# A change to a kernel

A Trainium2 kernel in Tile. Each change is traced through the code before it is run; then its result is given, and at the end why.

## The inputs

From the reference program:

~~~python
kernel_name = 'mk_macaron_d1_jaxref_r8_0da64a'
_drawn_inputs = setup_inputs
def setup_inputs(seed: int=0):
    np.random.seed(seed)
    _w = jnp.asarray
    def _L0_attn_setup():
        import jax, jax.numpy as jnp
        import numpy as np
        BATCH, SEQ, D_EMBED, N_HEADS, D_HEAD = (1, 256, 128, 16, 64)
        MASK_VAL = 10000000000.0
        key = jax.random.key(seed)
        ks = jax.random.split(key, 5)
        s = 1.0 / np.sqrt(D_EMBED).astype(np.float32)
        return {'x': jax.random.normal(ks[0], (BATCH, SEQ, D_EMBED), jnp.float32), 'W_Q': jax.random.normal(ks[1], (N_HEADS, D_HEAD, D_EMBED), jnp.float32) * s, 'W_K': jax.random.normal(ks[2], (N_HEADS, D_HEAD, D_EMBED), jnp.float32) * s, 'W_V': jax.random.normal(ks[3], (N_HEADS, D_HEAD, D_EMBED), jnp.float32) * s, 'W_O': jax.random.normal(ks[4], (N_HEADS, D_EMBED, D_HEAD), jnp.float32) * s}
    _L0_attn_in = _L0_attn_setup()
    def _L0_ffn_setup():
        import jax, jax.numpy as jnp
        import numpy as np
        NEG_INF = jnp.float32(-1000000000.0)
        def _router(x, Wr, br, top_k=2):
            logits = jnp.einsum('bsd,de->bse', x, Wr) + br
            _, top_idx = jax.lax.top_k(logits, top_k)
            num_experts = logits.shape[-1]
            mask = jnp.any(top_idx[..., None] == jnp.arange(num_experts), axis=-2)
            sparse_logits = jnp.where(mask, logits, NEG_INF)
            weights = jax.nn.softmax(sparse_logits, axis=-1)
            return (weights, top_idx, mask)
        key = jax.random.key(seed)
        ks = jax.random.split(key, 8)
        B, S, D, E, H = (4, 256, 128, 8, 512)
        sd = 1.0 / np.sqrt(D)
        sh = 1.0 / np.sqrt(H)
        x = jax.random.normal(ks[0], (B, S, D), dtype=jnp.float32)
        Wr = jax.random.normal(ks[1], (D, E), dtype=jnp.float32) * sd
        br = jnp.zeros((E,), dtype=jnp.float32)
        W1 = jax.random.normal(ks[2], (E, D, H), dtype=jnp.float32) * sd
        b1 = jnp.zeros((E, H), dtype=jnp.float32)
        W2 = jax.random.normal(ks[3], (E, H, D), dtype=jnp.float32) * sh
        b2 = jnp.zeros((E, D), dtype=jnp.float32)
        return {'x': x, 'Wr': Wr, 'br': br, 'W1': W1, 'b1': b1, 'W2': W2, 'b2': b2}
    _L0_ffn_in = _L0_ffn_setup()
    _d = {'L0_attn_x': _L0_attn_in['x'], 'L0_attn_W_Q': _L0_attn_in['W_Q'], 'L0_attn_W_K': _L0_attn_in['W_K'], 'L0_attn_W_V': _L0_attn_in['W_V'], 'L0_attn_W_O': _L0_attn_in['W_O'], 'L0_ffn_Wr': _L0_ffn_in['Wr'], 'L0_ffn_br': _L0_ffn_in['br'], 'L0_ffn_W1': _L0_ffn_in['W1'], 'L0_ffn_b1': _L0_ffn_in['b1'], 'L0_ffn_W2': _L0_ffn_in['W2'], 'L0_ffn_b2': _L0_ffn_in['b2']}
    _x0 = _d['L0_attn_x']
    _d['L0_attn_x'] = jax.random.normal(jax.random.fold_in(jax.random.key(seed), 1), (8, 512, 128), dtype=_x0.dtype)
    del _x0
    return _d
def setup_inputs(seed=0):
    import zlib
    import numpy as np
    out = dict(_drawn_inputs(seed))
    spreads = {'L0_ffn_br': (0.0, 0.1), 'L0_ffn_b1': (0.0, 0.1), 'L0_ffn_b2': (0.0, 0.1)}
    factors = {}
    for name, (base, spread) in spreads.items():
        noise = np.random.default_rng([zlib.crc32(name.encode()), seed]).standard_normal(out[name].shape)
        drawn = base * np.exp(spread * noise) if base else spread * noise
        out[name] = jnp.asarray(drawn.astype(out[name].dtype))
    for name, factor in factors.items():
        out[name] = (out[name] * factor).astype(out[name].dtype)
    return out
~~~

## The kernel

This version passes the check below. Parts that the changes do not touch are left out, as marked.

~~~python
from contextlib import ExitStack, contextmanager, nullcontext
import concourse.bass as bass
import concourse.tile as tile
from concourse import bass_isa, mybir
from concourse._compat import with_exitstack
F32 = mybir.dt.float32
F16 = mybir.dt.float16
BF = mybir.dt.bfloat16
I32 = mybir.dt.int32
AF = mybir.ActivationFunctionType
ALU = mybir.AluOpType
AX = mybir.AxisListType
PSUM = bass.MemoryType.PSUM
DRAM = bass.MemoryType.DRAM
NB, SEQ, D = 8, 512, 128
NH, DH = 16, 64
NE, HID = 8, 512
TS = SEQ // 128
WCOLS = 4 * HID
EPS = 1e-5
NEG = -1e9
PSC = 2.0 ** 14
LIFT = 14 * 0.6931471805599453
PAIRS = ((0, 0), (1, 0), (0, 1))
FIRST, LAST = 0, NB - 1
FFN1 = [[1, 2], [3, 4, 5, 6, 7]]
FFN2 = [[0, 1, 2], [3, 4], [5, 6]]
ROOM = {"a": [[1, 2], [0, 1, 2], [5, 6]], "b": [[3, 4, 5, 6, 7], [3, 4]]}
AHEAD = 4
def drain(steps):
    for _ in steps:
        pass
class Kernel:
    def __init__(self, ctx, tc, a):
        self.ctx, self.tc, self.nc, self.a = ctx, tc, tc.nc, a
        self.groups = self.turn = 0
        self.wdma = []
        self.pool_gate = None
        self.queued = {}
        self.pulse = []
    def pool(self, name, bufs, **kw):
        return self.ctx.enter_context(self.tc.tile_pool(name=name, bufs=bufs, **kw))
    def constants(self):
        nc = self.nc
        c = self.pool("const", 1)
        self.c = c
        self.lift = c.tile([128, 2], F32, name="lift")
        nc.vector.memset(self.lift[:, 0:1], 2.0 ** 3)
        nc.vector.memset(self.lift[:, 1:2], 2.0 ** 12)
        self.zero = c.tile([128, 2 * D], F16, name="zero")
        nc.vector.memset(self.zero, 0.0)
        maskf = c.tile([128, 128], F32, name="maskf")
# ... lines 53 to 57 left out
        self.mask = c.tile([128, 512], BF, name="mask")
        nc.vector.memset(self.mask, 0.0)
        nc.vector.tensor_copy(self.mask[:, 384:], maskf)
        low = c.tile([128, 128], F32, name="low")
# ... lines 62 to 66 left out
        self.lowb = c.tile([128, 128], BF, name="lowb")
        nc.vector.tensor_copy(self.lowb, low)
        self.onesb = c.tile([128, 128], BF, name="onesb")
        nc.vector.memset(self.onesb, 1.0)
        self.center = c.tile([128, 128], F32, name="center")
# ... lines 72 to 76 left out
        self.onesp = c.tile([1, 128], F32, name="onesp")
        nc.vector.memset(self.onesp, 1.0 / D)
        self.r8 = c.tile([128, NE], F32, name="r8")
        for e in range(NE):
            nc.vector.memset(self.r8[:, e : e + 1], float(NE - e))
        self.tri = c.tile([128, NE, NE], F32, name="tri")
        nc.vector.memset(self.tri, 0.0)
        self.tri128 = c.tile([128, NE, NE], F32, name="tri128")
# ... lines 85 to 89 left out
        ji = c.tile([24, 64], I32, name="ji")
        nc.gpsimd.iota(ji, pattern=[[1, 64]], base=0, channel_multiplier=0)
        self.jf = c.tile([24, 64], F32, name="jf")
        nc.vector.tensor_copy(self.jf, ji)
        pi = c.tile([24, 1], I32, name="pi")
        nc.gpsimd.iota(pi, pattern=[[0, 1]], base=0, channel_multiplier=1)
        self.later = c.tile([24, 2], F32, name="later")
# ... lines 97 to 101 left out
        self.pf = c.tile([24, 1], F32, name="pf")
        nc.vector.tensor_copy(self.pf, pi)
        nc.vector.tensor_scalar(pi, pi, NE - 2, None, ALU.bitwise_and)
        pe = c.tile([24, 1], F32, name="pe")
        nc.vector.tensor_copy(pe, pi)
        self.pair = c.tile([24, NE // 2], F32, name="pair")
# ... lines 108 to 111 left out
        self.one_hot = c.tile([3 * NE, NE], BF, name="one_hot")
        nc.vector.tensor_scalar(self.one_hot, self.jf[:, 0:NE], self.pf, None, ALU.is_equal)
        self.pick = c.tile([3 * NE, NE], BF, name="pick")
# ... lines 115 to 117 left out
    def warm_up(self):
        ps = self.mtile([128, 2 * D], "ps_0")
        for _ in range(20):
            self.nc.tensor.matmul(ps, lhsT=self.zero[:, 0:D], rhs=self.zero, start=True, stop=True)
    def pools(self):
        self.small = self.pool("small", 4)
        self.mid = self.pool("mid", 2)
        self.xp = self.pool("x", 5)
        self.rowp = self.pool("rows", 7)
        self.pm = self.pool("pm", 2, space=PSUM)
        self.psS = self.pool("psS", 2, space=PSUM)
        self.psH = self.pool("psH", 1, space=PSUM)
        self.psZ = self.pool("psZ", 1, space=PSUM)
        self.pyf = self.pool("pyf", 1, space=PSUM)
        self.routep = self.pool("routep", 1)
        self.top = self.pool("top", 1)
        self.bx = self.pool("bx", 2)
        self.bw = self.pool("bw", 5)
        self.bh = self.pool("bh", 4)
        self.by = self.pool("by", 2)
        self.gp = self.pool("gp", 3)
        self.dram = self.pool("dram", 1, space=DRAM)
        self.x = {}
        self.x2d = self.dram.tile([NB, 128, TS, D], F32, name="x2d")
        self.A = self.c.tile([128, 2, NH, D], F16, name="A")
        self.wv = self.c.tile([128, 2, NH * DH], F16, name="wvs")
        self.wo = self.c.tile([128, 2, 8, D], F16, name="wos")
        self.room = {
            k: self.dram.tile([max(8 * len(p) + NE - 1 for p in v) * 128, 2 * D], F16, name="xs" + k)
            for k, v in ROOM.items()
        }
    def mtile(self, shape, name):
        return self.pm.tile(shape, F32, name=name, tag="m")
    def rtile(self, shape, name):
        if self.wide:
            return self.mtile(shape, name)
        return self.htile(shape, name)
    def htile(self, shape, name):
        self.turn ^= 1
        return self.psH.tile(shape, F32, name=name, tag=f"h{self.turn}")
    def all_max(self, cols, name):
        ar = self.c.tile([128, cols.shape[1]], F32, name=name + "ar")
        self.nc.gpsimd.partition_all_reduce(ar, cols, 128, bass_isa.ReduceOp.max)
        return ar
    def powers(self, m, p, r):
        nc = self.nc
        nc.vector.tensor_scalar(m, m, 2.0 ** -100, None, ALU.max)
        nc.vector.tensor_scalar(
            p.bitcast(I32), m.bitcast(I32), 0x7F800000, None, ALU.bitwise_and
        )
        nc.vector.reciprocal(r, p)
    def split(self, hi, lo, w, scale):
        nc = self.nc
        nc.scalar.activation(hi, w, AF.Copy, scale=scale)
        nc.vector.scalar_tensor_tensor(lo, w, scale, hi, ALU.mult, ALU.subtract)
    def load_x(self, b, again=False):
        t = self.xp.tile([128, TS, D], F32, name="x")
        src = self.x2d[b] if again else self.a["x"][b].rearrange("(t p) d -> p t d", p=128)
        self.nc.sync.dma_start(out=t, in_=src)
        self.x[b] = t
    def load_weights(self, st):
        nc, a = self.nc, self.a
        w = {}
        w["wr"] = st.tile([128, NE], F32, name="wr")
        w["br"] = st.tile([1, NE], F32, name="br")
        w["b1"] = st.tile([3 * NE, HID], F32, name="b1")
        w["b2"] = st.tile([3 * NE, D], F32, name="b2")
        nc.sync.dma_start(out=w["wr"], in_=a["Wr"])
        nc.sync.dma_start(out=w["br"], in_=a["br"])
        nc.sync.dma_start(out=w["b1"], in_=a["b1"].unsqueeze(0).to_broadcast([3, NE, HID]))
        nc.sync.dma_start(out=w["b2"], in_=a["b2"].unsqueeze(0).to_broadcast([3, NE, D]))
        w["w1"] = [st.tile([128, 2, HID], F32, name=f"w1{g}", tag=f"w1{g}") for g in range(4)]
        w["w2"] = [st.tile([128, 2, 4, D], F32, name=f"w2{g}") for g in range(4)]
        self.load_pair(w, 0)
        return w
    def load_pair(self, w, g):
        nc, a, e = self.nc, self.a, slice(2 * g, 2 * g + 2)
        nc.sync.dma_start(out=w["w1"][g], in_=a["W1"][e].rearrange("e d h -> d e h"))
        nc.sync.dma_start(
            out=w["w2"][g], in_=a["W2"][e].rearrange("e (q p) d -> p e q d", p=128)
        )
    def load_more_weights(self, st, w):
        nc, a = self.nc, self.a
        w["wq"] = st.tile([DH, NH, D], F32, name="wq")
        w["wk"] = st.tile([DH, NH, D], F32, name="wk")
        nc.sync.dma_start(out=w["wq"], in_=a["WQ"].rearrange("a h e -> h a e"))
        nc.sync.dma_start(out=w["wk"], in_=a["WK"].rearrange("a h e -> h a e"))
    def load_last_weights(self, st, w):
        nc, a = self.nc, self.a
        w["wv"] = st.tile([128, NH * DH], F32, name="wv", tag="w10")
        w["wo"] = st.tile([128, 8, D], F32, name="wo", tag="w11")
        nc.sync.dma_start(out=w["wv"], in_=a["WV"])
        nc.sync.dma_start(out=w["wo"], in_=a["WO"].rearrange("(g p) e -> p g e", p=128))
    def maximum(self, out, src):
        self.nc.vector.tensor_reduce(out, src, AX.X, ALU.max, apply_absolute_value=True)
    def third(self, k, parts, w):
        nc = self.nc
        nc.scalar.copy(parts, w)
        if k < 2:
            nc.vector.scalar_tensor_tensor(
                w, parts, self.later[:, k : k + 1], w, ALU.mult, ALU.add
            )
    def bound(self, out, junk, w):
        return self.nc.scalar.activation(junk, w, AF.Abs, accum_out=out).ins
    def first_steps(self, st, w, ends):
        nc, c = self.nc, self.c
        self.wd = self.dram.tile([NE, 128, WCOLS], F16, name="wd")
        w["st"] = [st.tile([128, 2, WCOLS], F16, name=f"wst{g}") for g in range(4)]
        w["b1s"] = st.tile([3 * NE, HID], BF, name="b1s")
        w["b1m"] = st.tile([128, 1], F32, name="b1m")
        w["hot"] = [c.tile([3 * NE, 2], BF, name=f"hot{g}") for g in range(4)]
        self.b2 = c.tile([3 * NE, D], BF, name="b2s")
        self.u_y = c.tile([128, 4], F32, name="u_y")
        s_y = c.tile([128, 4], F32, name="s_y")
# ... lines 232 to 242 left out
        mx = st.tile([128, 2], F32, name="mxr")
# ... lines 244 to 248 left out
        p = c.tile([128, 1], F32, name="p_r")
        s = c.tile([128, 1], F32, name="s_r")
        self.powers(m[:, 0:1], p, s)
        nc.vector.tensor_scalar(s, s, 2.0 ** 5, None, ALU.mult)
        self.u_r = c.tile([128, 1], F32, name="u_r")
        nc.vector.tensor_scalar(self.u_r, p, 2.0 ** -7, None, ALU.mult)
        self.wr = c.tile([128, 2, NE], F16, name="wrs")
        self.split(self.wr[:, 0, :], self.wr[:, 1, :], ps, s)
    def pair_weights(self, st, w, g):
        nc, c, wst = self.nc, self.c, w["st"][g]
        mx = st.tile([128, 2], F32, name="mx", bufs=2)
# ... lines 260 to 275 left out
        p = c.tile([128, 2], F32, name=f"p_f{g}")
        s = c.tile([128, 2], F32, name=f"s_f{g}")
# ... lines 278 to 303 left out
    def pairs_done(self, w):
        nc, K = self.nc, 3 * NE
        v = self.c.tile([K, 4], F32, name="syv")
        nc.vector.tensor_tensor(v, self.pair, w["sy"][0:K, :], ALU.mult)
        self.s_y = self.c.tile([K, 1], F32, name="sye")
        nc.vector.tensor_reduce(self.s_y, v, AX.X, ALU.add)
        self.hot = self.c.tile([K, NE], BF, name="hot")
        nc.vector.tensor_scalar(self.hot, self.one_hot, self.s_y, None, ALU.mult)
    def attn_weights(self, st, w):
        nc, c = self.nc, self.c
        A = [st.tile([128, 8, D], F32, name="A32", tag=f"w1{2 + g}") for g in range(2)]
        mx = st.tile([128, 6], F32, name="mx2")
# ... lines 316 to 335 left out
        p = c.tile([128, 3], F32, name="p_a")
        r = c.tile([128, 3], F32, name="r_a")
        self.powers(ar[:, 0:3], p, r)
        self.rho = c.tile([128, 1], F32, name="rho")
        nc.vector.tensor_scalar(self.rho, p[:, 2:3], 2.0 ** -10, 1.0, ALU.mult, ALU.max)
        rr = c.tile([128, 1], F32, name="rr")
        nc.vector.reciprocal(rr, self.rho)
        s = c.tile([128, 3], F32, name="s_a")
# ... lines 344 to 346 left out
        self.u_a = c.tile([128, 1], F32, name="u_a")
        nc.vector.tensor_scalar(self.u_a, p[:, 2:3], 2.0 ** -8, rr, ALU.mult, ALU.mult)
        nc.vector.tensor_scalar(self.u_a, self.u_a, rr, None, ALU.mult)
        self.u_o = c.tile([128, 1], F32, name="u_o")
# ... lines 351 to 364 left out
    def stats(self, seqs, shift):
        nc, g = self.nc, self.nc.gpsimd
        n = TS * len(seqs)
        with self.tc.high_priority(offset=1500) if self.urgent else nullcontext():
            st = self.small.tile([128, n, 6], F32, name=f"bst{n}", bufs=3 if n == TS else 1)
            mv = self.small.tile([128, n, 2], F32, name=f"bmv{n}", bufs=3 if n == TS else 1)
            for i, b in enumerate(seqs):
                for t in range(TS):
                    nc.vector.bn_stats(st[:, TS * i + t, :], self.x[b][:, t, :])
            for t in range(n):
                nc.vector.bn_aggr(mv[:, t, :], st[:, t, :])
            v, r, t2 = (
                self.small.tile([128, n], F32, name=f"{k}{n}", bufs=3 if n == TS else 1)
                for k in ("lnv", "lnr", "lnt")
            )
            g = nc.vector if self.early else g
            g.tensor_scalar(v, mv[:, :, 1], EPS, None, ALU.add)
            g.tensor_scalar(
                r.bitcast(I32), v.bitcast(I32), -0.5, float(0x5F3759DF), ALU.mult, ALU.add
            )
            for _ in range(3):
                g.tensor_tensor(t2, r, r, ALU.mult)
                g.tensor_tensor(t2, t2, v, ALU.mult)
                g.tensor_scalar(t2, t2, -0.5, 1.5, ALU.mult, ALU.add)
                g.tensor_tensor(r, r, t2, ALU.mult)
            if shift:
                g.tensor_tensor(t2, v, r, ALU.mult)
                g.tensor_tensor(mv[:, :, 0], mv[:, :, 0], t2, ALU.subtract)
                g.tensor_scalar(r, r, 4.0, None, ALU.mult)
            else:
                g.tensor_tensor(r, r, self.rho.to_broadcast([128, n]), ALU.mult)
        return {
            b: (mv[:, TS * i : TS * i + TS, 0:1], r[:, TS * i : TS * i + TS])
            for i, b in enumerate(seqs)
        }
    def norm(self, b, st):
        nc, x, g = self.nc, self.x[b], self.nc.gpsimd
        mean, r = st[b]
        with self.tc.high_priority(offset=1500) if self.urgent else nullcontext():
            xn = self.mid.tile([128, TS, D], F32, name="xn")
            shape = [128, TS, D]
            if self.early:
                for t in range(TS):
# ... lines 408 to 410 left out
                    ).ins
            else:
                g.tensor_tensor(xn, x, mean.to_broadcast(shape), ALU.subtract)
                g.tensor_tensor(xn, xn, r.unsqueeze(2).to_broadcast(shape), ALU.mult)
        return xn
    def enter(self, piece, i, b, st=None):
        nc = self.nc
        xn = self.norm(b, st or self.stats([b], shift=True))
        rows = self.rowp.tile([128, TS, 2, D], F16, name="rows")
        piece["rows"].append(rows)
        nc.scalar.copy(rows[:, :, 0, :], xn)
        e = nc.vector if self.early else nc.gpsimd
        e.tensor_tensor(rows[:, :, 1, :], xn, rows[:, :, 0, :], ALU.subtract)
        xt = self.mid.tile([128, TS, 2, D], F16, name="xrt", bufs=3)
        self.last_enter = nc.sync.dma_start_transpose(
            xt.rearrange("p t l d -> p (t l) d"), rows.rearrange("p t l d -> p (t l d)")
        ).ins
        piece["xrt", i] = xt
    def logits(self, piece, i, b):
        nc, xt = self.nc, piece["xrt", i]
        ps = self.rtile([128, TS, NE], "ps_r")
        for t in range(TS):
            for k, (wl, xl) in enumerate(((0, 0), (1, 0), (0, 1))):
                nc.tensor.matmul(
                    ps[:, t, :], lhsT=xt[:, t, xl, :], rhs=self.wr[:, wl, :],
                    start=(k == 0), stop=(k == 2),
                )
        nc.vector.tensor_scalar(
            piece["logits"][:, TS * i : TS * i + TS, :], ps, self.u_r, None, ALU.mult
        )
    def open_piece(self, seqs, name):
        T = TS * len(seqs)
        nblk = 2 * T + NE - 1
        lp = self.routep
        piece = {
            "seqs": seqs, "T": T, "nblk": nblk, "rows": [], "name": name,
            "logits": lp.tile([128, T, NE], F32, name="lg" + name),
            "w": lp.tile([128, T, 2], F32, name="w" + name),
            "pos": lp.tile([128, T, 2], I32, name="pos" + name),
            "eid": lp.tile([1, nblk], I32, name="eid" + name),
            "sel": lp.tile([3 * NE, nblk], BF, name="sel" + name),
            "xs": self.room[next(k for k in ROOM if seqs in ROOM[k])][0 : nblk * 128, :],
            "ys": self.dram.tile([nblk * 128, D], F32, name="ys" + name),
        }
        piece["send"], piece["work"] = self.scatter(piece), self.blocks(piece)
        return piece
    def clear(self, k, first, last):
        r = self.room[k][first * 128 : last * 128, :].rearrange("(p r) c -> p r c", p=128)
        self.nc.sync.dma_start(
            out=r, in_=self.zero.unsqueeze(1).to_broadcast([128, last - first, 2 * D])
        )
    def behind(self, ins):
        return nullcontext() if ins is None else self.tc.issue_after(ins)
    def top_two(self, L, T):
        nc, tp = self.nc, self.top
        shape = [128, T, NE]
        r8 = self.r8.unsqueeze(1).to_broadcast(shape)
        m = [tp.tile([128, T], F32, name=f"tm{k}") for k in range(2)]
        oh = [tp.tile(shape, F32, name=f"oh{k}") for k in range(2)]
        v = tp.tile(shape, F32, name="tv")
        iv = tp.tile([128, T], F32, name="ti")
        src = L
        for k in range(2):
            nc.vector.tensor_reduce(m[k], src, AX.X, ALU.max)
            nc.vector.tensor_tensor(v, src, m[k].unsqueeze(2).to_broadcast(shape), ALU.is_equal)
            nc.vector.tensor_tensor(v, v, r8, ALU.mult)
            nc.vector.tensor_reduce(iv, v, AX.X, ALU.max)
            nc.vector.tensor_tensor(oh[k], r8, iv.unsqueeze(2).to_broadcast(shape), ALU.is_equal)
            if k == 0:
                src = tp.tile(shape, F32, name="tl2")
                nc.vector.scalar_tensor_tensor(src, oh[0], -3e38, L, ALU.mult, ALU.add)
        return m, oh, r8
    def shares(self, m, oh, T, out):
        nc, tp = self.nc, self.top
        mm = tp.tile([128, T], F32, name="mm")
        nc.vector.tensor_scalar(mm, m[0], NEG, None, ALU.max)
        ex = tp.tile([128, 3, T], F32, name="ex")
        nc.vector.tensor_tensor(ex[:, 0, :], m[0], mm, ALU.subtract)
# ... lines 489 to 491 left out
        den = tp.tile([128, T], F32, name="tden")
# ... lines 493 to 499 left out
        v = tp.tile([128, T, NE], F32, name="tv")
        u = tp.tile([128, T], F32, name="ti")
# ... lines 502 to 509 left out
    def dense(self, b, piece, weights, hot):
# ... lines 511 to 515 left out
        share = self.top.tile(shape, F32, name="share")
# ... lines 517 to 521 left out
        def first(n):
            e, q = divmod(n, 4)
            w = weights(e)
            pool, tag = ((self.psS, "s"), (self.psS, "s"), (self.psZ, "z"), (self.psH, "h0"))[n % 4]
            hps = pool.tile([128, 512], F32, name="hps", tag=tag)
            for k, (wl, xl) in enumerate(PAIRS):
                nc.tensor.matmul(
                    hps, lhsT=w[:, wl * 512 + q * 128 : wl * 512 + q * 128 + 128],
                    rhs=xt[:, :, xl, :], start=(k == 0), stop=(k == 2),
                )
            h = self.bh.tile([128, 2, 512], F16, name="h")
            a = nc.scalar.activation(h[:, 0, :], hps, AF.Relu)
            d = nc.vector.scalar_tensor_tensor(
                h[:, 1, :], hps, 0.0, h[:, 0, :], ALU.max, ALU.subtract
            )
            self.pulse.append((a.ins, d.ins))
            return h
        count = 4 * NE
        h = {n: first(n) for n in range(2)}
        for n in range(count):
# ... lines 542 to 545 left out
            if q == 0:
                pool, tag = ((self.pyf, "y"), (self.psH, "h1"))[e % 2]
                y = pool.tile([128, TS, D], F32, name="yps", tag=tag)
# ... lines 549 to 561 left out
            if q == 3:
                if e % 2 == 0:
                    wt = self.top.tile([128, TS, 2], F32, name="wt", bufs=2)
# ... lines 565 to 573 left out
                else:
                    yw = self.mid.tile([128, TS, D], F32, name="xn")
# ... lines 576 to 582 left out
    def in_order(self, *engines):
        traced = self.nc.cur_bb.bb.instructions
        last = traced[-1]
        yield
        assert traced is self.nc.cur_bb.bb.instructions
        start = next(k for k in reversed(range(len(traced))) if traced[k] is last) + 1
        for i in traced[start:]:
            if i.engine not in engines:
                continue
            before = self.queued.get(i.engine)
            if before is not None:
                self.tc.add_manual_dep(
                    i, before.name,
                    mybir.DependencyInfo(
                        mybir.DependencyClass.NoSync, mybir.DependencyReason.DATA
                    ),
                    reason="in_order",
                )
            self.queued[i.engine] = i
    def dispatch(self, piece):
        nc, tc = self.nc, self.tc
        T, nblk, L = piece["T"], piece["nblk"], piece["logits"]
# ... lines 605 to 607 left out
        M = tp.tile([128, T + 1, NE], BF, name="tM")
# ... lines 609 to 619 left out
        nb = tp.tile([128, NE], F32, name="nbk")
        nc.vector.tensor_scalar(nb, ps[:, T, :], 1.0 / 128, 63.5 / 128, ALU.mult, ALU.add)
        nc.vector.tensor_scalar(nb, nb, 2.0 ** 23, -(2.0 ** 23), ALU.add, ALU.add)
        tt = tp.tile([128, NE, NE], F32, name="ttri")
        wide = nb.unsqueeze(1).to_broadcast([128, NE, NE])
        nc.vector.tensor_tensor(tt, self.tri128, wide, ALU.mult)
        base = tp.tile([128, NE], F32, name="base")
        nc.vector.tensor_reduce(base, tt, AX.X, ALU.add)
        v = tp.tile(shape, F32, name="tv")
        R = tp.tile(shape, F32, name="tl2")
        nc.vector.tensor_tensor(R, ps[:, 0:T, :], base.unsqueeze(1).to_broadcast(shape), ALU.add)
        pf = tp.tile([128, T, 2], F32, name="pf")
# ... lines 632 to 635 left out
        ti = tp.tile([128, NE, NE], F32, name="ttri2")
        nc.vector.tensor_tensor(ti, self.tri, wide, ALU.mult)
        incl = tp.tile([128, NE], F32, name="incl")
        nc.vector.tensor_reduce(incl, ti, AX.X, ALU.add)
        K = 3 * NE
        ge = tp.tile([K, nblk, NE], BF, name="ge")
# ... lines 642 to 645 left out
        ef = tp.tile([K, nblk], F32, name="ef")
# ... lines 647 to 653 left out
    def scatter(self, piece):
        nc, tc, T = self.nc, self.tc, piece["T"]
        assert len(piece["rows"]) == len(piece["seqs"])
        yield from self.dispatch(piece)
        yield
        group = f"scatter{self.groups}"
        self.groups += 1
        for t in range(T):
            for k in range(2):
                ins = nc.gpsimd.indirect_dma_start(
                    out=piece["xs"][:, :],
                    out_offset=bass.IndirectOffsetOnAxis(ap=piece["pos"][:, t, k : k + 1], axis=0),
                    in_=piece["rows"][t // TS][:, t % TS].rearrange("p l d -> p (l d)"),
                    in_offset=None,
                )
                ins = ins.ins
                tc.declare_no_dep(ins, group=group, reason="the rows written are distinct")
                tc.add_to_no_dep_group(group, ins)
            yield
    def fetch(self, piece, j):
        nc, tc = self.nc, self.tc
        nblk = piece["nblk"]
        if j >= nblk:
            return
        if j % 4 == 0:
            n = min(4, nblk - j)
            xt = self.bx.tile([128, 2, 512], F16, name="xt")
# ... lines 681 to 690 left out
        wt = self.bw.tile([128, WCOLS], F16, name="wt")
# ... lines 692 to 696 left out
    def hidden(self, piece, j):
# ... lines 698 to 700 left out
        wt, xt, c = piece["wt", j], piece["xt", j // 4], j % 4 * 128
# ... lines 702 to 710 left out
        h = self.bh.tile([128, 2, 512], F16, name="h")
# ... lines 712 to 716 left out
    def blocks(self, piece):
        nc = self.nc
        nblk = piece["nblk"]
        drain(piece["send"])
        for j in range(AHEAD):
            self.fetch(piece, j)
        self.hidden(piece, 0)
        yield
        for j in range(nblk):
            self.fetch(piece, j + AHEAD)
            self.hidden(piece, j + 1)
            yield
            if j % 4 == 0:
                yps = self.pyf.tile([128, 4, D], F32, name="yps", tag="y")
            wt, h, y = piece.pop(("wt", j)), piece.pop(("h", j)), yps[:, j % 4, :]
            nc.tensor.matmul(
                y, lhsT=piece["sel"][:, j : j + 1].to_broadcast([3 * NE, 128]), rhs=self.b2,
                start=True, stop=False,
            )
            for k, (wl, hl) in enumerate(PAIRS):
                for q in range(4):
                    w = 1024 + wl * 512 + q * 128
                    nc.tensor.matmul(
                        y, lhsT=h[:, hl, q * 128 : q * 128 + 128], rhs=wt[:, w : w + 128],
                        start=False, stop=(k == 2 and q == 3),
                    )
            if j % 4 == 3 or j == nblk - 1:
                n, g = j % 4 + 1, j - j % 4
                yo = self.by.tile([128, 4, D], F32, name="yo")
                nc.scalar.copy(yo[:, 0:n, :], yps[:, 0:n, :])
                nc.sync.dma_start(
                    out=piece["ys"][g * 128 : (g + n) * 128, :].rearrange(
                        "(j p) d -> p j d", p=128
                    ),
                    in_=yo[:, 0:n, :],
                )
            yield
    def combine(self, piece, i, b, t):
        nc, x = self.nc, self.x[b]
        drain(piece["work"])
        g = self.gp.tile([128, 2, D], F32, name="g")
# ... lines 758 to 774 left out
    def finish(self, piece, i, b):
        with self.behind(self.wdma[-1]):
            self.load_x(b, again=True)
        for t in range(TS):
            with self.behind(self.pool_gate):
                self.combine(piece, i, b, t)
            yield
        self.nc.sync.dma_start(
            out=self.a["out"][b].rearrange("(t p) d -> p t d", p=128), in_=self.x[b]
        )
    def attn_pools(self):
        self.ap = self.pool("attn", 2)
        self.vp = self.pool("vp", 2)
        self.zp1 = self.pool("zp1", 1)
        self.yp = self.pool("yp", 4)
        self.pp = self.pool("pp", 3)
        self.hp = self.pool("hp", 2)
        self.tp = self.pool("tp", 3)
    def attn_in(self, b):
        nc = self.nc
        xn = self.norm(b, self.stats([b], shift=False))
        rows = self.mid.tile([128, 2, TS, D], F16, name="arow")
        nc.scalar.copy(rows[:, 0], xn)
        e = nc.vector if self.early else nc.gpsimd
        last = e.tensor_tensor(rows[:, 1], xn, rows[:, 0], ALU.subtract)
        xt = self.ap.tile([128, 2, SEQ], F16, name="axt")
        nc.sync.dma_start_transpose(
            xt.rearrange("p l (t d) -> p (l t) d", d=128), rows.rearrange("p l t d -> p (l t d)")
        )
        return {"b": b, "xt": xt, "last": last.ins}
    def values(self, s, half, t):
        nc, xt = self.nc, s["xt"]
        if t == 0:
            V = self.vp.tile([128, TS, 2, 8, DH + 1], F16, name="V")
            self.nc.vector.memset(V[:, :, 0, :, DH], 1.0)
            self.nc.vector.memset(V[:, :, 1, :, DH], 0.0)
            s["V", half] = V
        V = s["V", half]
        ps = self.mtile([128, 512], "ps_v")
        for k, (wl, xl) in enumerate(PAIRS):
            nc.tensor.matmul(
                ps, lhsT=xt[:, xl, t * 128 : t * 128 + 128],
                rhs=self.wv[:, wl, half * 512 : half * 512 + 512],
                start=(k == 0), stop=(k == 2),
            )
        ps = ps.rearrange("p (h d) -> p h d", d=DH)
        nc.scalar.copy(V[:, t, 0, :, 0:DH], ps)
        nc.vector.tensor_tensor(V[:, t, 1, :, 0:DH], ps, V[:, t, 0, :, 0:DH], ALU.subtract)
    def project(self, s, h):
        nc, xt = self.nc, s["xt"]
        ps = self.mtile([128, 512], "ps_y")
        for k, (al, xl) in enumerate(PAIRS):
            nc.tensor.matmul(
                ps, lhsT=self.A[:, al, h, :], rhs=xt[:, xl, :], start=(k == 0), stop=(k == 2)
            )
        y = self.yp.tile([128, 2, 512], F16, name="yT")
        self.split(y[:, 0, :], y[:, 1, :], ps, self.u_a)
        s["y", h] = y
    def scores(self, s, hp, n):
        nc, xt = self.nc, s["xt"]
        if n == 0:
            for h in (2 * hp, 2 * hp + 1):
                s["P", h] = self.pp.tile([128, 1280], F32, name="P32")
# ... lines 838 to 841 left out
        ps = self.psS.tile([128, 512], F32, name="ps_s", tag="s")
# ... lines 843 to 850 left out
        for hd, i, off in bank:
            w = 128 * (i + 1)
            o = 64 * i * (i + 1)
            P = s["P", 2 * hp + hd][:, o : o + w]
            nm = self.small.tile([128, 1], F32, name="nm", bufs=8)
# ... lines 856 to 862 left out
    def lifted(self, b, h):
        return h % 2 == 1
    def split_p(self, s, h):
        nc, P = self.nc, s["P", h]
        hl = self.hp.tile([128, 2, 1280], F16, name="Phl")
# ... lines 868 to 875 left out
        pt = self.tp.tile([128, 2, 10, 128], F16, name="PT")
# ... lines 877 to 880 left out
    def mix(self, s, h):
        nc = self.nc
        PT = s.pop(("PT", h))
        half, j = divmod(h, 8)
        V = s["V", half]
        zp = self.psZ.tile([128, TS, DH + 1], F32, name="zp", tag="z")
# ... lines 887 to 895 left out
        R = self.small.tile([128, TS], F32, name="R")
        nc.vector.reciprocal(R, zp[:, :, DH])
        if j % 2 == 0:
            s["zn"] = self.mid.tile([128, TS, 2, DH], F32, name="zn")
# ... lines 900 to 903 left out
        if j == 0:
            s["zt"] = self.zp1.tile([128, TS, 2, 512], F16, name="zt")
# ... lines 906 to 912 left out
        if j == 7:
            z = self.ap.tile([128, TS, 8, 128], F16, name="zT")
# ... lines 915 to 919 left out
            s["zT", half] = z
    def attn_out(self, s, i):
        nc, b = self.nc, s["b"]
        ps = self.mtile([128, D], "ps_o")
        n = 0
        for half in range(2):
            for c in range(4):
                for wl, zl in PAIRS:
                    nc.tensor.matmul(
                        ps, lhsT=s["zT", half][:, i, zl * 4 + c, :],
                        rhs=self.wo[:, wl, half * 4 + c, :],
                        start=(n == 0), stop=(n == 23),
                    )
                    n += 1
        x = self.x[b]
        nc.vector.scalar_tensor_tensor(
            x[:, i, :], ps, self.u_o, x[:, i, :], ALU.mult, ALU.add
        )
        if i == TS - 1:
            nc.sync.dma_start(out=self.x2d[b], in_=x)
    def run(self):
# ... lines 941 to 943 left out
        self.urgent = True
        self.constants()
        self.pools()
        p1 = [self.open_piece(s, f"a{i}") for i, s in enumerate(FFN1)]
        p2 = [self.open_piece(s, f"b{i}") for i, s in enumerate(FFN2)]
        where1 = {b: (p, i) for p in p1 for i, b in enumerate(p["seqs"])}
        where2 = {b: (p, i) for p in p2 for i, b in enumerate(p["seqs"])}
        where2[LAST] = None
        logits = self.routep.tile([128, TS, NE], F32, name="lg")
        ends = {"rows": [], "logits": logits}
        with self.tc.tile_pool(name="stage", bufs=1) as st:
            PE, ACT, DVE, POOL, SP = (
                e.engine for e in (nc.tensor, nc.scalar, nc.vector, nc.gpsimd, nc.sync)
            )
            with self.in_order(PE, ACT, DVE, SP):
# ... lines 959 to 968 left out
                for k in range(3):
                    self.third(k, self.b2, w["b2"])
                next(pairs[0])
                self.logits(ends, 0, FIRST)
            self.early = False
            def weights(e):
                return w["st"][e // 2][:, e % 2]
            def hot(e):
                return w["hot"][e // 2][:, e % 2 : e % 2 + 1]
            dense = self.dense(FIRST, ends, weights, hot)
            with self.in_order(DVE), self.tc.high_priority(offset=4000):
                next(pairs[0])
                next(pairs[0])
                next(dense)
                next(pairs[1])
                next(pairs[1])
            with self.tc.high_priority(offset=3000):
                attn = self.attn_weights(st, w)
                def route():
                    p = p1[0]
                    m = self.stats(p["seqs"], shift=True)
                    yield
                    yield
                    yield
                    for i, b in enumerate(p["seqs"]):
                        self.enter(p, i, b, m)
                        yield
                    yield
                    yield
                    for i, b in enumerate(p["seqs"]):
                        self.logits(p, i, b)
                    yield
                    yield from p["send"]
                routing = route()
                plan = {}
                def at(step, *when):
                    for n in when:
                        plan.setdefault(n, []).append(step)
                at(pairs[0], 0)
                at(pairs[1], 1, 2, 3, 4)
                at(pairs[2], 3, 5, 8, 9, 10, 11)
                at(pairs[3], 12, 14, 17, 18, 19, 20)
                at(routing, 2, 3, 4, 6, 8, 12, 13, 16, 24, 26, *range(27, 32))
                at(attn, 14, 15, 16, 17, 21, 22, 23, 25, 28, 29, 30)
                for n, _ in enumerate(dense):
                    a, d = self.pulse[max(0, n - 1)]
                    with self.behind(a), self.behind(d):
                        for g in plan.get(n, []):
                            next(g, None)
                    if n == 23:
                        self.pairs_done(w)
                        with self.behind(self.last_wd):
                            self.clear("a", 0, 31)
                drain(attn)
                drain(routing)
            with self.behind(self.last_wd):
                self.clear("b", 0, 47)
        self.attn_pools()
        self.early = True
        with self.in_order(PE, ACT, DVE):
            seqs = {0: self.attn_in(0)}
        self.pool_gate = None
        for t in range(TS):
            self.values(seqs[0], 0, t)
        for h in range(2):
            self.project(seqs[0], h)
        self.early = False
        self.wide = False
        N = NB * 8
        events, paced = [], []
        def at(t, f, *args):
            events.append((t, f, args))
        def pace(gen, units, t0, t1):
            paced.append([gen, units, t0, t1, 0])
        def tick(t):
            events.sort(key=lambda e: e[0])
            while events and events[0][0] <= t:
                _, f, args = events.pop(0)
                f(*args)
            for p in paced:
                gen, units, t0, t1, done = p
                want = min(units, int(units * (t - t0) / (t1 - t0) + 1e-6))
                while p[4] < want:
                    next(gen, None)
                    p[4] += 1
        def begin(b, t):
            if t == 0:
                load(b)
            self.early = b == 1
            with self.behind(self.pool_gate):
                self.combine(*where1[b], b, t)
            if t == TS - 1:
                seqs[b] = self.attn_in(b)
                self.pool_gate = None if self.early else seqs[b]["last"]
            self.early = False
        def enter(p, i, b):
            with self.behind(self.pool_gate):
                self.enter(p, i, b)
        def load(b):
            with self.behind(self.wdma[-1]):
                self.load_x(b)
        def ffn(p, t0, t1):
            pace(p["work"], 2 * p["nblk"] + 1, t0, t1)
        def send(p, t, t0, t1):
            at(t, next, p["send"])
            pace(p["send"], p["T"] + 1, t0, t1)
        def done(p, t0, t1):
            n = len(p["seqs"])
            for i, b in enumerate(p["seqs"]):
                pace(self.finish(p, i, b), TS + 1, t0 + (t1 - t0) * i / n, t0 + (t1 - t0) * (i + 1) / n)
        p = p1[1]
        means = {}
        def measure(seqs):
            for b in seqs:
                if b > 4:
                    self.load_x(b)
            means.update(self.stats(seqs, shift=True))
        self.urgent = False
        at(0.1, measure, p["seqs"][0:2])
        at(1.0, measure, p["seqs"][2:])
        for i, b in enumerate(p["seqs"]):
            at((0.3, 0.6, 1.4, 1.7, 2.0)[i], lambda i, b: self.enter(p1[1], i, b, means), i, b)
            at((0.8, 1.1, 1.9, 2.2, 2.5)[i], self.logits, p, i, b)
        at(2.6, next, p["send"])
        at(3.2, next, p["send"])
        pace(p["send"], p["T"], 6.2, 8)
        def urge(v):
            self.urgent = v
        at(2.5, urge, True)
        ffn(p1[0], 0.3, 5.0)
        ffn(p1[1], 7.0, 21)
        for b, t0, t1 in ((1, 5.2, 6.0), (2, 9.2, 10), (3, 21.2, 21.8), (4, 24, 25), (5, 29, 31), (6, 37, 39), (7, 45, 47)):
            for t in range(TS):
                at(t0 + (t1 - t0) * t / (TS - 1), begin, b, t)
        for b in range(1, NB):
            for t in range(TS):
                at(8 * b - 0.6 + 0.35 * t, lambda b, t: self.values(seqs[b], 0, t), b, t)
        for b in range(NB - 1):
            for t in range(TS):
                at(8 * b + 9.4 + 0.8 * t, lambda b, t: self.attn_out(seqs[b], t), b, t)
            at(8 * b + 12.2, lambda b: enter(*where2[b], b), b)
            at(8 * b + 14.2, lambda b: self.logits(*where2[b], b), b)
        send(p2[0], 30.5, 31.5, 33)
        ffn(p2[0], 32.5, 47)
        done(p2[0], 47.5, 53)
        send(p2[1], 46.5, 47.5, 48.5)
        ffn(p2[1], 48.5, 60)
        done(p2[1], 60.5, 63.5)
        send(p2[2], 62.5, 63.2, 64)
        ffn(p2[2], 64, 65)
        tick(0)
        for n in range(N + 1):
            b, hp = divmod(n, 8)
            s = seqs.get(b)
            b1, hp1 = divmod(n + 1, 8)
            b0, hp0 = divmod(n - 1, 8)
            ops = []
            if n < N:
                ops.append(lambda: self.scores(s, hp, 0))
                if n + 1 < N:
                    ops.append(lambda: self.project(seqs[b1], 2 * hp1))
                ops.append(lambda: self.scores(s, hp, 1))
            if 1 <= n <= N:
                ops.append(lambda: self.mix(seqs[b0], 2 * hp0))
            if n < N:
                ops.append(lambda: self.scores(s, hp, 2))
                ops.append(lambda: self.split_p(s, 2 * hp))
                if n + 1 < N:
                    ops.append(lambda: self.project(seqs[b1], 2 * hp1 + 1))
                ops.append(lambda: self.scores(s, hp, 3))
            if 1 <= n <= N:
                ops.append(lambda: self.mix(seqs[b0], 2 * hp0 + 1))
            if n < N:
                ops.append(lambda: self.scores(s, hp, 4))
                ops.append(lambda: self.split_p(s, 2 * hp + 1))
                if hp < 4:
                    ops.append(lambda: self.values(s, 1, hp))
            for m, op in enumerate(ops):
                op()
                tick(n + (m + 1) / len(ops))
        for i, b in enumerate(p2[2]["seqs"]):
            drain(self.finish(p2[2], i, b))
        for t in range(TS):
            self.attn_out(seqs[LAST], t)
        self.early = True
        ends["rows"].clear()
        self.enter(ends, 0, LAST)
        self.logits(ends, 0, LAST)
        wts = {}
        def fetched(e):
            if e not in wts:
                wts[e] = self.bw.tile([128, WCOLS], F16, name="wt")
                with self.behind(self.wdma[-1]):
                    nc.sync.dma_start(out=wts[e], in_=self.wd[e])
            return wts[e]
        for e in range(4):
            fetched(e)
        n = 0
        final = self.dense(LAST, ends, fetched, lambda e: self.hot[:, e : e + 1])
        next(final)
        for _ in final:
            n += 1
# ... lines 1171 to 1176 left out
def macaron(ctx: ExitStack, tc: tile.TileContext, a):
    Kernel(ctx, tc, a).run()
def kernel(**inputs):
# ... lines 1180 to 1198 left out
    a = {
        k: nc.dram_tensor(k, list(v.shape), mybir.dt.from_np(v.dtype), kind="ExternalInput").ap()
        for k, v in host.items()
    }
    a["out"] = nc.dram_tensor("out", [NB, SEQ, D], F32, kind="ExternalOutput").ap()
# ... lines 1204 to 1209 left out
~~~

## The check

Each version is built for the chip and then run in the instruction-level simulator with its race detector on. The run must end, and the outputs must be finite and agree with the reference within bounds. A version can fail by a data race, a semaphore race, a deadlock, NaN or inf, wrong values, a read of memory that it has not written, or a refusal by the build. The simulator fills memory that was never written with NaN and refuses most reads of bytes that still belong to an earlier tile. Tile gives a tile its slot at its first write; tiles of one tag take their slots in the order in which the code first writes them, while other ready work may be reordered; a deadlock over slots is found when the kernel is built. The race detector takes semaphore waits and drains, with what follows from them, as order. Queue order serves between TensorE's matmuls and transposes, except in the row-tile case below; on another engine it does not order a compute instruction's write after an earlier compute instruction's read, whatever the distance. It also counts as data races, when nothing orders them, two engines on one PSUM bank and 32-partition quadrant, reads included; two matmuls from different row tiles of one tiling mode into one bank and quadrant; and two Pool instructions in which different Q7 cores both read or both write the same 16 partitions, the cores being counted from each operand's start partition. A wait on an engine's compute instruction covers its earlier compute instructions. Most reads of SBUF or PSUM bytes last written under another tensor's name are refused, padding included.

## Change 1, to the kernel above

~~~diff
--- before.py
+++ after.py
@@ -23,9 +23,9 @@
 LIFT = 14 * 0.6931471805599453
 PAIRS = ((0, 0), (1, 0), (0, 1))
 FIRST, LAST = 0, NB - 1
-FFN1 = [[1, 2], [3, 4, 5, 6, 7]]
+FFN1 = [[1, 2], [3, 4], [5, 6, 7]]
 FFN2 = [[0, 1, 2], [3, 4], [5, 6]]
-ROOM = {"a": [[1, 2], [0, 1, 2], [5, 6]], "b": [[3, 4, 5, 6, 7], [3, 4]]}
+ROOM = {"a": ["a0", "a2", "b1"], "b": ["a1", "b0", "b2"]}
 AHEAD = 4
 def drain(steps):
     for _ in steps:
@@ -122,7 +122,7 @@
     def pools(self):
         self.small = self.pool("small", 4)
         self.mid = self.pool("mid", 2)
-        self.xp = self.pool("x", 5)
+        self.xp = self.pool("x", 6)
         self.rowp = self.pool("rows", 7)
         self.pm = self.pool("pm", 2, space=PSUM)
         self.psS = self.pool("psS", 2, space=PSUM)
@@ -143,8 +143,7 @@
         self.wv = self.c.tile([128, 2, NH * DH], F16, name="wvs")
         self.wo = self.c.tile([128, 2, 8, D], F16, name="wos")
         self.room = {
-            k: self.dram.tile([max(8 * len(p) + NE - 1 for p in v) * 128, 2 * D], F16, name="xs" + k)
-            for k, v in ROOM.items()
+            k: self.dram.tile([(8 * 3 + NE - 1) * 128, 2 * D], F16, name="xs" + k) for k in ROOM
         }
     def mtile(self, shape, name):
         return self.pm.tile(shape, F32, name=name, tag="m")
@@ -449,7 +448,7 @@
             "pos": lp.tile([128, T, 2], I32, name="pos" + name),
             "eid": lp.tile([1, nblk], I32, name="eid" + name),
             "sel": lp.tile([3 * NE, nblk], BF, name="sel" + name),
-            "xs": self.room[next(k for k in ROOM if seqs in ROOM[k])][0 : nblk * 128, :],
+            "xs": self.room[next(k for k in ROOM if name in ROOM[k])][0 : nblk * 128, :],
             "ys": self.dram.tile([nblk * 128, D], F32, name="ys" + name),
         }
         piece["send"], piece["work"] = self.scatter(piece), self.blocks(piece)
@@ -1022,7 +1021,7 @@
                 drain(attn)
                 drain(routing)
             with self.behind(self.last_wd):
-                self.clear("b", 0, 47)
+                self.clear("b", 0, 31)
         self.attn_pools()
         self.early = True
         with self.in_order(PE, ACT, DVE):
@@ -1076,46 +1075,52 @@
             n = len(p["seqs"])
             for i, b in enumerate(p["seqs"]):
                 pace(self.finish(p, i, b), TS + 1, t0 + (t1 - t0) * i / n, t0 + (t1 - t0) * (i + 1) / n)
-        p = p1[1]
         means = {}
         def measure(seqs):
             for b in seqs:
                 if b > 4:
-                    self.load_x(b)
-            means.update(self.stats(seqs, shift=True))
-        self.urgent = False
-        at(0.1, measure, p["seqs"][0:2])
-        at(1.0, measure, p["seqs"][2:])
-        for i, b in enumerate(p["seqs"]):
-            at((0.3, 0.6, 1.4, 1.7, 2.0)[i], lambda i, b: self.enter(p1[1], i, b, means), i, b)
-            at((0.8, 1.1, 1.9, 2.2, 2.5)[i], self.logits, p, i, b)
-        at(2.6, next, p["send"])
-        at(3.2, next, p["send"])
-        pace(p["send"], p["T"], 6.2, 8)
-        def urge(v):
-            self.urgent = v
-        at(2.5, urge, True)
-        ffn(p1[0], 0.3, 5.0)
-        ffn(p1[1], 7.0, 21)
-        for b, t0, t1 in ((1, 5.2, 6.0), (2, 9.2, 10), (3, 21.2, 21.8), (4, 24, 25), (5, 29, 31), (6, 37, 39), (7, 45, 47)):
+                    load(b)
+            with self.behind(self.pool_gate):
+                means.update(self.stats(seqs, shift=True))
+        def admit(b):
+            p, i = where1[b]
+            with self.behind(self.pool_gate):
+                self.enter(p, i, b, means)
+        def first(p, start, step, t0, t1, t2):
+            at(start, measure, p["seqs"])
+            for i, b in enumerate(p["seqs"]):
+                at(start + 0.4 + step * i, admit, b)
+                at(start + 1.2 + step * i, self.logits, p, i, b)
+            at(t0, next, p["send"])
+            at(t0 + 0.5, next, p["send"])
+            pace(p["send"], p["T"], t1, t2)
+        def second(b, t, step):
+            for i in range(TS):
+                at(t + step * i, lambda i: self.attn_out(seqs[b], i), i)
+            if where2[b]:
+                at(t + 3.5 * step, lambda: enter(*where2[b], b))
+                at(t + 6 * step, lambda: self.logits(*where2[b], b))
+        first(p1[1], 0.1, 0.5, 2.6, 3.6, 5.0)
+        ffn(p1[0], 0.2, 4.8)
+        ffn(p1[1], 6.5, 15)
+        first(p1[2], 10.1, 0.6, 13.5, 14.5, 16)
+        ffn(p1[2], 17, 29)
+        for b, t0, t1 in ((1, 5.2, 6.0), (2, 9.2, 10), (3, 16.5, 18), (4, 25, 27), (5, 31, 32), (6, 37, 39), (7, 45, 47)):
             for t in range(TS):
                 at(t0 + (t1 - t0) * t / (TS - 1), begin, b, t)
         for b in range(1, NB):
             for t in range(TS):
                 at(8 * b - 0.6 + 0.35 * t, lambda b, t: self.values(seqs[b], 0, t), b, t)
         for b in range(NB - 1):
-            for t in range(TS):
-                at(8 * b + 9.4 + 0.8 * t, lambda b, t: self.attn_out(seqs[b], t), b, t)
-            at(8 * b + 12.2, lambda b: enter(*where2[b], b), b)
-            at(8 * b + 14.2, lambda b: self.logits(*where2[b], b), b)
+            second(b, 8 * b + 9.4, 0.8) if b < 6 else second(b, 8 * b + 9.0, 0.4)
         send(p2[0], 30.5, 31.5, 33)
         ffn(p2[0], 32.5, 47)
         done(p2[0], 47.5, 53)
         send(p2[1], 46.5, 47.5, 48.5)
         ffn(p2[1], 48.5, 60)
         done(p2[1], 60.5, 63.5)
-        send(p2[2], 62.5, 63.2, 64)
-        ffn(p2[2], 64, 65)
+        send(p2[2], 60, 60.5, 61.5)
+        ffn(p2[2], 61.5, 65)
         tick(0)
         for n in range(N + 1):
             b, hp = divmod(n, 8)
~~~

### Trace

1. Hunks in order.
 - `FFN1` becomes three pieces: a0=[1,2], a1=[3,4], a2=[5,6,7]. `ROOM` lists piece names.
 - The `x` pool goes from 5 to 6 slots of 4·128·4 = 2048 bytes per partition.
 - Both rooms get (8·3+7)·128 = 31·128 rows; room b had 47·128.
 - `open_piece` picks the room by `name`.
 - `clear("b", 0, 47)` becomes `clear("b", 0, 31)`.
 - The schedule: the `urge` switch is gone, `measure` uses `load` and the gate, `admit`, `first` and `second` are new, and the times of `ffn`, `begin` and `send` move.

2. Does every piece find a room that is large enough? `nblk = 2 * T + NE - 1` gives 23 for T=8 and 31 for T=12. The names are `f"a{i}"` and `f"b{i}"`. Room a holds a0 (23), a2 (31) and b1 (23). Room b holds a1 (23), b0 (31) and b2 (23). All six names occur once, and none exceeds 31 blocks. `clear("a", 0, 31)` and `clear("b", 0, 31)` each cover a whole room, so padding rows that no scatter writes are zero, or a finite row from an earlier piece under the same tensor name.

3. Can a room be overwritten while an older piece still needs it? Room a: a0 is read by `ffn(p1[0], 0.2, 4.8)`, a2 scatters from 14.5 to 16 and is read from 17 to 29, and b1 scatters from 47.5 and is read until 60. Room b: a1 scatters 3.6–5.0 and is read 6.5–15, b0 scatters 31.5–33 and is read 32.5–47, b2 scatters 60.5–61.5 and is read 61.5–65. Users never overlap in trace order. `declare_no_dep` binds only members of one group, and `self.groups += 1` gives each piece its own group, so the dependencies between pieces and on the clears remain tracked. b0's ffn begins at 32.5, before its send pacing ends, but `drain(piece["send"])` runs first.

4. Are logits and rows complete before each dispatch? For a1: `admit` at 0.5 and 1.0, logits at 1.3 and 1.8, first `next` at 2.6. For a2: admits at 10.5, 11.1, 11.7, logits at 11.3, 11.9, 12.5, first `next` at 13.5. The assertion `len(piece["rows"]) == len(piece["seqs"])` sees 2 and 3. For b2: `second(6, 57.0, 0.4)` gives attn_out at 57.0–58.2, enter at 58.4, logits at 59.4; the send now starts at 60. Sequence 5 has logits at 54.2. For b1, sequence 4 has logits at 46.2 against 46.5, and for b0, sequence 2 at 30.2 against 30.5. Each is in time.

5. Is `attn_out` for b=6 at 57.0 too early for its `zT`? Head 15 is mixed at n = 8·6+8 = 56, inside the ops of that step; `tick` reaches 57 only after the last op of that step. Both halves exist, and 57.0 runs after that mix. The next `zT` (half 0 of sequence 7) is written at n = 60, after 58.2. Two slots suffice.

6. Is any combine ahead of its blocks? `begin` for 1 starts at 5.2 after a0 ended at 4.8. For 2 it is 9.2. For 3 it is 16.5, after a1 ended at 15. For 4 it is 25, for 5 it is 31 after a2 ended at 29. `drain(piece["work"])` in `combine` guards it in any case. The block generator yields 1+2·23 = 47 or 1+2·31 = 63 times, equal to `2 * p["nblk"] + 1`.

7. Do the `x` slots run into a cycle? Sequences 3 and 4 must be loaded in left-out early lines, as `if b > 4` says; those lines do not change. At 10.1 the live tiles are x0 (until `enter` at 12.2), x1 (begun 5.2, until 20.2), x2 (begun 9.2, until 28.2), and new x5, x6, x7. That is six, the new count; old x3 and x4 ended with the admits at 0.5 and 1.0. x5 to x7 end with admits at 10.5–11.7. The load of x3 at 16.5 finds x0 and x5–x7 released. At 31: x3, x4, x5. At 47.5: x5, x6, x7 plus one tile of `finish`. No load precedes in the code the last reader whose slot it needs, so the cycle does not form.

8. Other rotating tags. `axt` has two slots: `attn_in(3)` at 18 replaces xt1, whose last `project` is at n=14; `attn_in(4)` at 27 replaces xt2, last used at n=23; `attn_in(5)` at 32 replaces xt3, last used at n=31. Every `attn_in(b)` precedes `values` at 8b−0.6 (18 < 23.4, 27 < 31.4, 32 < 39.4). `xrt` has three: enters 5, 6, 7, 0 at 10.5, 11.1, 11.7, 12.2 with logits at 11.3, 11.9, 12.5, 14.2; at 12.2 only 7 and 0 are pending. `rows` has seven: at 12.2 three of a2 and one of b0 are live, and a2's go by 16.

9. Statistics tiles with one slot: `bst8`, `bmv8` and the rest served a0 and [3,4] before too; n=12 serves [5,6,7] once. a0's norms are traced before 0.1. `means.update` keeps handles to both sets, and the size-12 set is separate from the size-8 set.

10. Could the gate be circular? At 0.1 `pool_gate` is None, so `behind` is `nullcontext`. At 10.1 it is `seqs[2]["last"]`, a GpSimd instruction traced at 10; `issue_after` ties only later GpSimd instructions to it. All edges point backwards in the code. `measure` shadows `seqs` with its parameter but calls the outer `load`, bound before any tick. `second` takes `b` as a parameter, so its lambdas do not bind late.

11. Does leaving `urgent` true alter order wrongly? It only changes priority for stats and norm; data dependencies stay tracked, and the old schedule ran the later sequences with it true as well. GpSimd operands remain SBUF tiles, in keeping with the Trainium skill's page on PSUM, which bars GpSimd from PSUM.

12. Does a PSUM tile held across the dispatch yield meet others of its tag? Between 2.6 and 3.1, between 13.5 and 14.0, and between 60 and 60.5 no logits event falls; sequence 0's logits come at 14.2. The body of `dispatch` is partly left out, but the alternating `h` tags see no foreign tile there.

13. Space: `x` adds 2048 bytes. The `top` tiles shrink as T goes from 20 to 12: `oh0`, `oh1`, `tv`, `tl2` by 256 bytes each, `ge` by 256, `tM` by 128, and several small ones. `routep` sums stay near equal (T 20 against 8+12; blocks 47 against 54). Net growth is a few hundred bytes at most; the total cannot be formed from the printed lines.

14. Weighing: no fault follows from the printed lines. The riskiest new access is the load of 5, 6 and 7 at 10.1 beside x0, x1 and x2, closed by `self.pool("x", 6)`. The next is the reuse of room a by a2, closed by its group having its own name. The remaining doubts are the space total and the reordering of ready work under priority. The forecast is a pass.

Verdict before the run: it passes the check (chance of passing: 84 in 100).

### Result

The version passed the check.

## Why change 1 passed

A near version deadlocked:

~~~text
DeadlockException: Deadlock detected!
Tile x_4955 (needed by I-4956, InstDMACopy from kernel.py::175) is waiting for a slot of tag 'x' (without tag= or offset=, a tile's tag is its name) of pool 'x' (bufs=5); all of that tag's slots are held by x_251, x_3530, x_4600, x_4951, x_4953.
Tile yps_6423 (needed by I-6424, InstMatmult from kernel.py::731) is waiting for a slot of tag 'y' of pool 'pyf' (bufs=1); all of that tag's slots are held by yps_5960.
[cut]
~~~

From that version to this one:

~~~diff
--- before.py
+++ after.py
@@ -123,5 +123,5 @@
         self.small = self.pool("small", 4)
         self.mid = self.pool("mid", 2)
-        self.xp = self.pool("x", 5)
+        self.xp = self.pool("x", 6)
         self.rowp = self.pool("rows", 7)
         self.pm = self.pool("pm", 2, space=PSUM)
~~~

The easiest place to break is `first(p1[2], 10.1, 0.6, 13.5, 14.5, 16)`. Its `measure` traces three loads together, through `load(b)`, for `p["seqs"]` = [5, 6, 7]. Tiles 0, 1 and 2 are then still in use, since their last `enter` calls are traced at 12.2, 20.2 and 28.2. That makes six live tiles, and `self.xp = self.pool("x", 6)` has a slot for each.

The near version differs only by `self.pool("x", 5)`. Its message shows `x_4955` waiting while five tiles hold every slot. By their numbers these are likely sequences 0, 1, 2, 5 and 6, with 7 waiting.

Tiles 5 and 6 are released only after `admit`, whose norm needs the joint statistics over all three, so also tile 7. Tile 0 is released by a later `enter`, whose `xn` likely has to follow the `xn` of 5, 6 and 7 under that one tag. The cycle closes. The wait on `yps_6423` is likely a consequence. The deciding rule, slots given at first write in code order within a tag, comes from the check's statement; the message confirms the shortage.

On a chip. No chip run of this version is shown, and a pass in the simulator leaves that open.

The trace in hindsight. The forecast was right, and step 7 decided it. Its count at 10.1, three old tiles plus "new x5, x6, x7", is six, and the near run failed at exactly that sixth tile. Recounted times, blocks, yields and byte differences agree with the code. No step here is shown to be false, but step 12 claimed more than it had checked. It looked only at logits events, while blocks of a0 and a1 are also traced between 2.6 and 3.1 and between 13.5 and 14.0, and the lines of `hidden` that take their PSUM tile are left out. It rested on left-out lines of `dispatch` too, and step 13 could not form the space total; the pass settles both for this build, along with the doubt about reordering under priority. Step 7 also took the early loads of 3 and 4 from `if b > 4`, without seeing those lines.

To carry over. When a re-timed schedule loads several tiles of one tag at once, count the tiles still awaiting their last reader at that point in code order. Compare the sum with `bufs`, noting whether a joint statistic ties the new tiles' release to the last load.
